# A change to a kernel

A Trainium2 kernel in raw Bass. Each change is traced through the code before it is run; then its result is given, and at the end why.

## The inputs

From the reference program:

~~~python
kernel_name = 'mk_metaformer_d4_conv_nchw256_r4_7f9c5d'
~~~

The reference program's inputs, by name, type and shape:

~~~text
x: float32 [2, 64, 64, 64]
L0_conv_Wa: float32 [64, 64]
L0_conv_ba: float32 [64]
L0_conv_Wb: float32 [64, 64]
L0_conv_bb: float32 [64]
L0_conv_Wg: float32 [64, 64]
L0_conv_bg: float32 [64]
L0_conv_Wo: float32 [64, 64]
L0_conv_bo: float32 [64]
L0_ffn_router_w: float32 [8, 64]
L0_ffn_w1: float32 [8, 64, 64]
L0_ffn_b1: float32 [8, 64]
L0_ffn_w2: float32 [8, 64, 64]
L0_ffn_b2: float32 [8, 64]
L1_conv_w: float32 [8, 72, 8]
L1_conv_b: float32 [64]
L1_ffn_W_gat: float32 [64, 16]
L1_ffn_att_src: float32 [4, 4]
L1_ffn_att_dst: float32 [4, 4]
L1_ffn_b_gat: float32 [16]
L1_ffn_ln_gamma: float32 [16]
L1_ffn_ln_beta: float32 [16]
L1_ffn_W1: float32 [4, 64, 128]
L1_ffn_b1: float32 [4, 128]
L1_ffn_W2: float32 [4, 128, 64]
L1_ffn_b2: float32 [4, 64]
L1_ffn_edge_index: int32 [2, 262144]
L2_conv_qkv_w: float32 [192, 64]
L2_conv_qkv_b: float32 [192]
L2_conv_dwc_w: float32 [64, 1, 5, 5]
L2_conv_dwc_b: float32 [64]
L2_conv_norm_w: float32 [64]
L2_conv_proj_w: float32 [64, 64]
L2_conv_proj_b: float32 [64]
L2_ffn_Wg: float32 [64, 8]
L2_ffn_bg: float32 [8]
L2_ffn_W1: float32 [8, 64, 256]
L2_ffn_b1: float32 [8, 256]
L2_ffn_W2: float32 [8, 256, 64]
L2_ffn_b2: float32 [8, 64]
L3_conv_dw_weight: float32 [64, 1, 7, 7]
L3_conv_dk_w1: float32 [16, 64]
L3_conv_dk_b1: float32 [16]
L3_conv_dk_w2: float32 [196, 16]
L3_conv_dk_b2: float32 [196]
L3_conv_cg_w1: float32 [16, 64]
L3_conv_cg_b1: float32 [16]
L3_conv_cg_w2: float32 [64, 16]
L3_conv_cg_b2: float32 [64]
L3_ffn_router_w: float32 [8, 64]
L3_ffn_w1: float32 [8, 64, 64]
L3_ffn_b1: float32 [8, 64]
L3_ffn_w2: float32 [8, 64, 64]
L3_ffn_b2: float32 [8, 64]
~~~

## The kernel

This version passes the check below. Parts that the changes do not touch are left out, as marked.

~~~python
from contextlib import ExitStack
import concourse.bass as bass
from concourse import mybir
F32 = mybir.dt.float32
I32 = mybir.dt.int32
BF16 = mybir.dt.bfloat16
ALU = mybir.AluOpType
ACT = mybir.ActivationFunctionType
AX = mybir.AxisListType.X
P = 128
B, C, IMG = 2, 64, 64
TOK = B * IMG * IMG
NT = TOK // P
TPB = NT // B
# ... lines 15 to 23 left out
HEADS, GE = 4, 4
TAPS = 32
ROW = HEADS * GE + HEADS
ACC = ROW + HEADS
# ... lines 28 to 30 left out
def program(nc, d, out, scratch, stages):
    with ExitStack() as ctx:
        def sb(name, shape, dt=F32, c=ctx):
            return c.enter_context(nc.sbuf_tensor(name, shape, dt))
        def sem(name):
            return ctx.enter_context(nc.semaphore(name))
# ... lines 37 to 44 left out
        gates = sb("gates", [P, NT, 8])
# ... lines 46 to 58 left out
        W = {}
# ... lines 60 to 62 left out
        def wt(stage, name, shape, dt=F32):
            n = 1
            for s in shape[1:]:
# ... lines 66 to 71 left out
            ap = wmem[r][0:shape[0], at:at + words]
            if dt is not F32:
                ap = ap.bitcast(dt)
            if len(shape) == 3:
                ap = ap.rearrange("p (a b) -> p a b", b=shape[2])
            if len(shape) == 4:
                ap = ap.rearrange("p (a b c) -> p a b c", b=shape[2], c=shape[3])
# ... lines 79 to 83 left out
        def bcast_row(ap, n=P):
            return ap.rearrange("(o n) -> o n", o=1).broadcast_to([n, ap.shape[0]])
# ... lines 86 to 92 left out
        for s in range(8):
# ... lines 94 to 104 left out
            if s in FFN:
# ... lines 106 to 120 left out
                if s == 3:
                    load(s, wt(s, "w_gat", [P, 32]), d["L1_ffn_W_gat"])
                    for n in ("att_src", "att_dst", "b_gat", "ln_gamma", "ln_beta"):
# ... lines 124 to 184 left out
        has = spare(NT)
        start_f = spare(NT)
        start_i = spare(NT, I32)
        end_i = spare(NT, I32)
        part_i = spare(NT, I32)
        part_f = spare(NT)
        cont = spare(NT)
# ... lines 192 to 213 left out
        with region() as r:
            hid = sb("hid", [P, RING, 2, 512], F32, r)
            gate_parts = sb("gate_parts", [P, TPB, 2, 32], BF16, r)
# ... lines 217 to 236 left out
        with region() as r:
            src_i = sb("src_i", [P, EPP + 2 * WIN], I32, r)
            same = pos_all[:, :].bitcast(F32)
            a_dst_e = sb("a_dst_e", [P, EPP, HEADS], F32, r)
            idx_ring = sb("idx_ring", [P, 2, WIN], I32, r)
            rows = sb("rows", [P, 2, WIN, ROW], F32, r)
            h_tok = sb("h_tok", [P, NT, ROW], F32, r)
            a_dst = sb("a_dst", [P, NT, HEADS], F32, r)
            first_i = sb("first_i", [P, 1], I32, r)
            first_f = sb("first_f", [P, 1], F32, r)
            last_dst = sb("last_dst", [P, 2], F32, r)
            prev_dst = sb("prev_dst", [P, 2], F32, r)
            join = sb("join", [P, 2], F32, r)
            last = sb("last", [P, 3, ROW], F32, r)
            last_t = sb("last_t", [ROW, 8, P + 1], F32, r)
            carry = sb("carry", [P, ACC], F32, r)
            carry_b = sb("carry_b", [P, 3, ACC], BF16, r)
            spec_row = sb("spec_row", [P, ROW], F32, r)
            e_spec = sb("e_spec", [P, NT, HEADS], F32, r)
            spec_off = sb("spec_off", [P, NT], F32, r)
            with region() as q:
                dst_i = sb("dst_i", [P, EPP], I32, q)
                dst_f = sb("dst_f", [P, EPP], F32, q)
                sorted_e = packed
            with region() as q:
                z = packed[:, HEADS * GE * WIN:HEADS * GE * WIN + WIN * HEADS].bitcast(F32).rearrange("p (w h) -> p w h", w=WIN)
                e4 = sb("e4", [P, HEADS, WIN], F32, q)
                restart = sb("restart", [P, WIN], F32, q)
                runmax = sb("runmax", [P, 2, HEADS, WIN + 1], F32, q)
                expo = sb("expo", [P, 2, HEADS, WIN], F32, q)
                scale = sb("scale", [P, 2, 2, HEADS, WIN], F32, q)
                msg = packed[:, 0:HEADS * GE * WIN].bitcast(F32).rearrange("p (h e w) -> p h e w", h=HEADS, e=GE)
                sums = sb("sums", [P, 2, WIN, ACC], F32, q)
        with region() as r:
            sb("below_tok_end", [P, EPP + 2 * WIN], F32, r)
# ... lines 272 to 277 stand in the diff
            tmp = sb("tmp", [P, NT, ROW], F32, r)
            sc1 = sb("sc1", [P, NT], F32, r)
            sc2 = sb("sc2", [P, NT], F32, r)
        sems = {}
        def S(name):
            if name not in sems:
                sems[name] = sem(name)
            return sems[name]
        s_gath = [sem("s_gathered0"), sem("s_gathered1")]
        s_yout = [sem("s_sums_out0"), sem("s_sums_out1")]
        sorted_d, start_d, row_d, adst_d, sums_d = (scratch[n] for n in ("sorted", "start", "row", "adst", "sums"))
        MIXERS = (0, 2, 4, 6)
        CONV_ADDS = 33
        last_stage = max(stages)
        def steps(st, name):
            if name in ("centred", "squared", "var", "std", "rstd", "rstd_back", "chan"):
                return 8
            if name == "y_ready":
                return 8 if st in FFN else 0
            if name == "x_sum":
                return 8 if st in (1, 7) else 0
            if name in ("img_low", "img_up"):
                return 8 if st in (2, 4, 6) else 0
            if name == "conv":
                return 16 if st in (2, 4, 6) else 0
            if name == "conv_add":
                return CONV_ADDS if st in (2, 4, 6) else 0
            if name in ("conv_below", "img_zero"):
                return int(st in (2, 4, 6))
            if st not in FFN:
                return 0
            if name in ("up", "hid"):
                return 16 * FFN[st][0] * FFN[st][1] // P
            if name == "down":
                return 8 * FFN[st][0] * FFN[st][1] // P
            if name in ("gate_rows", "gate_rows_t"):
                return 8
            if name in ("spread", "scaled"):
                return 16 * min(FFN[st][0] * FFN[st][1] // P, FFN[st][0])
            if name == "router":
                return 2 * int(st != 3)
            if name in ("gate_parts", "gate_in", "gate_exp"):
                return 2
            return int(name in ("ffn_spread", "parts_clear"))
        def at(st, name):
            return sum(steps(e, name) for e in stages if e < st)
# ... lines 324 to 327 left out
        def group(n):
            return slice(n * 512, (n + 1) * 512)
# ... lines 330 to 364 left out
        def ln_root(a, st, n):
# ... lines 366 to 368 left out
            nc.scalar.activation(r, ln_bank(st, n)[:, 0:P], ACT.Sqrt, bias=eps[:, e:e + 1]).then_inc(S("std"), 1)
        def ln_recip(v, st, n):
            v.wait_ge(S("std"), at(st, "std") + n + 1)
            v.reciprocal(rstd[:, n % 2, :], rstd[:, n % 2, :]).then_inc(S("rstd"), 1)
# ... lines 373 to 412 left out
        def ffn_tensor(pe, st):
# ... lines 414 to 419 left out
            def up(i):
# ... lines 421 to 425 left out
                for b in range(2):
                    h = slice(b * C, (b + 1) * C)
# ... lines 428 to 436 left out
            def spread(s):
# ... lines 438 to 442 left out
                for b in range(2):
                    r = slice(32 * b, 32 * b + 3 * E)
# ... lines 445 to 447 left out
            def down(i):
                n, k = divmod(i, NH)
                if k == 0:
                    if n >= 1:
                        pe.wait_ge(S("y_ready"), at(st, "y_ready") + n)
                    for j in range(3):
                        for b in range(2):
                            r = slice(32 * b, 32 * b + 3 * E)
# ... lines 456 to 491 left out
        def ffn_scalar(a, st):
            E, HD, _ = FFN[st]
            NH = E * HD // P
            def gate_exp(h):
                m = gs[1][:, h * TPB:(h + 1) * TPB]
                a.wait_ge(S("gate_in"), at(st, "gate_in") + h + 1)
                nc.scalar.activation(m, m, ACT.Exp).then_inc(S("gate_exp"), 1)
# ... lines 499 to 528 left out
        def gate_vector(v, link, st):
            E = FFN[st][0]
            n = TPB * E
            order = (order8 if E == 8 else order4)[:, :].unsqueeze(1).broadcast_to([P, TPB, E])
            def part(g, h):
                return g[:, h * n:(h + 1) * n].rearrange("p (t e) -> p t e", e=E)
            def each(g, h):
                return gs[g][:, h * TPB:(h + 1) * TPB]
            def bc(m):
                return m.unsqueeze(2).broadcast_to([P, TPB, E])
            def largest(h):
# ... lines 540 to 542 left out
                else:
                    v.wait_ge(S("router"), at(st, "router") + h + 1)
                    values = bank[4 + h][:, 0:n].rearrange("p (t e) -> p t e", e=E)
                    if st == 5:
                        link(v.tensor_tensor(d, values, W[st, "bg"].unsqueeze(1).broadcast_to([P, TPB, E]), ALU.add))
                        values = d
                link(v.tensor_reduce(each(0, h), values, AX, ALU.max))
                link(v.tensor_tensor(d, values, bc(each(0, h)), ALU.subtract))
                link(v.scalar_tensor_tensor(eq, d, 0.0, order, ALU.is_ge, ALU.mult))
                link(v.tensor_reduce(each(2, h), eq, AX, ALU.max))
                link(v.tensor_tensor(one, eq, bc(each(2, h)), ALU.is_equal))
                link(v.scalar_tensor_tensor(rest, one, 2 * NEG, d, ALU.mult, ALU.add))
                link(v.tensor_reduce(each(0, h), rest, AX, ALU.max))
                link(v.tensor_copy(each(1, h), each(0, h)))
                v.sem_inc(S("gate_in"), 1)
            def second(h):
# ... lines 559 to 561 left out
                link(v.tensor_reduce(each(2, h), eq, AX, ALU.max))
                link(v.tensor_tensor(two, eq, bc(each(2, h)), ALU.is_equal))
            def shares(h):
# ... lines 565 to 567 left out
                link(v.reciprocal(each(3, h), each(3, h)))
# ... lines 569 to 572 left out
                parts = gate_parts[:, h * TPB // 2:(h + 1) * TPB // 2, :, :].rearrange("p t b e -> p (t b) e")
                for i in range(3):
                    link(v.tensor_copy(parts[:, :, i * E:(i + 1) * E], G))
                    if i < 2:
                        link(v.tensor_tensor(G, G, parts[:, :, i * E:(i + 1) * E], ALU.subtract))
# ... lines 578 to 584 left out
        def ffn_spread(v, link, st):
# ... lines 586 to 592 left out
            link(v.tensor_copy(W[st, "spread"].rearrange("p (e w) -> p e w", w=w), expert_of.unsqueeze(2).broadcast_to([C, E, w])))
            for i in range(3):
                link(v.tensor_copy(b2_parts[:, i, :], b2))
                if i < 2:
                    link(v.tensor_tensor(b2, b2, b2_parts[:, i, :], ALU.subtract))
            link(v.memset(gate_parts[:, :, :, 3 * E:32], 0.0))
            v.sem_inc(S("ffn_spread"), 1)
        def ffn_vector(v, link, st, meanwhile=None):
# ... lines 601 to 613 left out
            for s in range(8 * NS + 8 // KS + 1):
# ... lines 615 to 622 left out
                if s < 8 * NS:
                    for b in range(2):
# ... lines 625 to 627 left out
                        v.tensor_tensor(blocks, blocks, bank[4 + b][:, :].unsqueeze(1).broadcast_to([P, KS, 512]), ALU.mult).then_inc(S("scaled"), 1)
                if behind(2) is not None:
                    ready(behind(2))
                if st != 7:
                    if behind(6) is not None:
                        ln_recip(v, st + 1, behind(6))
                    if behind(8) is not None:
                        n = behind(8)
                        ln_scale(v, st + 1, n)
                        if st == 5:
                            v.wait_ge(S("chan"), at(6, "chan") + n + 1)
                            v.tensor_reduce(pool8[:, n:n + 1], n_pair[:, group(n)], AX, ALU.add).then_inc(S("s6_pool8"), 1)
# ... lines 640 to 731 left out
        def conv_vector(v, link, st, between=None, after=None):
# ... lines 733 to 854 left out
        def l0_vector(v, link):
            v.wait_ge(*weights_in(0))
            x = x_pair[:, :].rearrange("p (h w) -> p h w", w=IMG)
            link(v.tensor_tensor(x, x, W[0, "bo"].unsqueeze(1).broadcast_to([P, IMG, IMG]), ALU.add))
# ... lines 859 to 862 left out
            for b in range(B):
                for g in range(8 * b, 8 * b + 8):
# ... lines 865 to 868 left out
                    v.tensor_tensor(b_h[:, c0:c0 + 8, :], bank[g % 2][C:P, :].rearrange("p (i l) -> p i l", l=C),
                                    W[0, "bb"][C:P].unsqueeze(1).broadcast_to([C, 8, C]), ALU.add).then_inc(S("s0_b"), 1)
# ... lines 871 to 884 left out
        def l2_tensor(pe):
            pe.wait_ge(*weights_in(4))
            for n in range(8):
                pe.wait_ge(S("chan"), at(4, "chan") + n + 1)
                for g in (2 * n, 2 * n + 1):
                    if g >= 2:
                        pe.wait_ge(S("s4_qkv"), g - 1)
                    for t in range(2):
                        for b in range(B):
                            r = slice(b * C, (b + 1) * C)
# ... lines 895 to 899 left out
                for b in range(B):
                    r = slice(b * C, (b + 1) * C)
                    m = nc.tensor.matmul(bank[4 + n % 2][r, :], W[4, "qkv"][r, 2 * C:], n_pair[r, group(n)], start=True, stop=True)
                m.then_inc(S("s4_v_t"), 1)
            def between(g):
                if g >= 8:
# ... lines 906 to 909 left out
                    for t in range(4):
                        T = 2 * (4 * n + t)
                        m = nc.tensor.transpose(bank[4 + n % 2][:, t * P:(t + 1) * P], sq_tok[:, T:T + 2, :].rearrange("p b c -> p (b c)"), ident[:, :])
                    m.then_inc(S("s4_q_t"), 1)
                if g == 12:
                    pe.wait_ge(S("s4_k"), 2)
                    for b in range(B):
                        for t in range(TPB):
                            m = nc.tensor.matmul(bank[6][b * C:(b + 1) * C, 0:C + 1], k_tok[:, 2 * t + b, :], v_tok[:, 2 * t + b, :], start=(t == 0), stop=(t == TPB - 1))
# ... lines 919 to 924 left out
            def att(n):
# ... lines 926 to 928 left out
                for t in range(4):
                    for b in range(B):
                        r = slice(b * C, (b + 1) * C)
# ... lines 932 to 941 left out
            def proj(n):
# ... lines 943 to 945 left out
                for b in range(B):
                    r = slice(b * C, (b + 1) * C)
# ... lines 948 to 959 left out
        def feature(j):
            kind, h = FEATURES[j]
            part = slice(h * TPB, (h + 1) * TPB)
            return kind, h, (k_tok if kind == "k" else q_tok)[:, part, :], sq_tok[:, part, :], ssq[:, int(kind == "q"), part]
        def features_scalar(a, i):
# ... lines 965 to 972 left out
            if 3 <= i < 7:
                kind, b, _, _, w = feature(i - 3)
                a.wait_ge(S(f"s4_{kind}_ssq"), b + 1)
                nc.scalar.activation(w, w, ACT.Sqrt).then_inc(S(f"s4_{kind}_norm"), 1)
        def features_vector(v, link, g):
            if 1 <= g < 5:
                kind, b, _, u, w = feature(g - 1)
                v.wait_ge(S(f"s4_{kind}_sq"), b + 1)
                link(v.tensor_reduce(w, u, AX, ALU.add))
                v.sem_inc(S(f"s4_{kind}_ssq"), 1)
            if 4 <= g < 8:
# ... lines 984 to 986 left out
                link(v.reciprocal(w, w))
                link(v.tensor_tensor(t if kind == "k" else u, t, w.unsqueeze(2).broadcast_to([P, TPB, C]), ALU.mult))
                v.sem_inc(S(f"s4_{kind}"), 1)
        def l2_scalar(a):
# ... lines 991 to 1002 left out
            for k in range(15):
                if k < 8:
                    T = slice(8 * k, 8 * k + 8)
                    a.wait_ge(S("s4_att"), k + 1)
                    nc.scalar.activation(q_tok[:, T, :], k_tok[:, T, :], ACT.Square).then_inc(S("s4_att_sq"), 1)
                if 0 <= k - 1 < 8:
                    w = ssq[:, 1, 8 * (k - 1):8 * k]
                    a.wait_ge(S("s4_att_ms"), k)
                    nc.scalar.activation(w, w, ACT.Sqrt).then_inc(S("s4_att_rms"), 1)
# ... lines 1012 to 1016 left out
        def l2_vector(v, link):
            v.wait_ge(*weights_in(4))
            link(v.memset(qkv_tok[:, :, 3 * C:], 1.0))
            link(v.tensor_tensor(W[4, "conv"], W[4, "proj"].unsqueeze(1).broadcast_to([P, 18, C]),
                                 W[4, "dwc"].unsqueeze(2).broadcast_to([P, 18, C]), ALU.mult))
            v.sem_inc(S("s4_conv_w"), 1)
            bias = W[4, "qkv_b"].unsqueeze(1).unsqueeze(1).broadcast_to([P, 2, 2, 3 * C])
# ... lines 1024 to 1043 left out
            def evacuate(n):
# ... lines 1045 to 1049 left out
                link(v.reciprocal(w, w))
                v.tensor_tensor(dst, src[:, :, :, 0:C], w.unsqueeze(3).broadcast_to([P, 4, 2, C]), ALU.mult).then_inc(S("s4_att"), 1)
            def mean_square(n):
                w = ssq[:, 1, 8 * n:8 * n + 8]
                v.wait_ge(S("s4_att_sq"), n + 1)
                link(v.tensor_reduce(w, q_tok[:, 8 * n:8 * n + 8, :], AX, ALU.add))
                v.tensor_scalar(w, w, 1.0 / C, 1e-5, ALU.mult, ALU.add).then_inc(S("s4_att_ms"), 1)
            def normed(n):
# ... lines 1058 to 1060 left out
                link(v.reciprocal(w, w))
                v.tensor_tensor(att_flat[:, n % 2, :].rearrange("p (t c) -> p t c", c=C), t, w.unsqueeze(2).broadcast_to([P, 8, C]), ALU.mult).then_inc(S("s4_att_done"), 1)
# ... lines 1063 to 1078 left out
        def l3_tensor(pe):
            pe.wait_ge(*weights_in(6))
            pe.wait_ge(S("s6_pool"), 1)
            for i, w in enumerate(("dk_w1", "cg_w1")):
                for b in range(B):
                    r = slice(b * C, (b + 1) * C)
# ... lines 1085 to 1109 left out
        def l3_vector(v, link):
            v.wait_ge(S("s6_pool8"), 8)
            link(v.tensor_reduce(pooled[:, :], pool8[:, :], AX, ALU.add))
# ... lines 1113 to 1115 left out
            link(v.tensor_copy(hid_rep[:, :, :], hid16[:, 0, :].unsqueeze(2).broadcast_to([16, B, P])))
# ... lines 1117 to 1120 left out
            for h in range(2):
                p = slice(h * C, (h + 1) * C)
# ... lines 1123 to 1131 left out
            for b in range(B):
                some = fused[:, b, :].rearrange("p (x n) -> p x n", x=4)[:, 0:3, 0:6]
                link(v.tensor_tensor(diag[:, b, :, :].rearrange("p (x n) c -> p x n c", x=4)[:, 0:3, 0:6, :],
                                     ident2[:, :].unsqueeze(1).unsqueeze(1).broadcast_to([P, 3, 6, C]),
                                     some.unsqueeze(3).broadcast_to([P, 3, 6, C]), ALU.mult))
# ... lines 1137 to 1142 left out
            for b in range(B):
                p = slice(b * C, (b + 1) * C)
# ... lines 1145 to 1158 left out
        def split_position(v, step, pos, part, tmp, tmp_i):
            quot, rest, off = tmp
# ... lines 1161 to 1165 left out
            step(v.tensor_tensor(part, part, off, ALU.subtract))
# ... lines 1167 to 1176 left out
        def graph_tensor(pe):
            for t in range(TPB):
# ... lines 1179 to 1183 left out
            nc.tensor.transpose(bank[3][0:NT, 0:P], part_f[:, :], ident[:, :]).then_inc(S("s3_lists_t"), 1)
            for q in range(16):
                pe.wait_ge(S("s3_list_rows"), 1)
                if q >= 4:
                    pe.wait_ge(S("s3_list_of"), q - 3)
                nc.tensor.matmul(bank[4 + q % 4][:, :], ones_b[0:NT, :], list_rows[:, q * 512:(q + 1) * 512], start=True, stop=True).then_inc(S("s3_list_t"), 1)
            pe.wait_ge(S("s3_last"), 1)
            for i in range(3):
                m = nc.tensor.transpose(bank[2][0:ROW, i * P:(i + 1) * P], last[:, i, :], ident[:, :])
            m.then_inc(S("s3_last_t"), 1)
            pe.wait_ge(S("s3_across"), 1)
            nc.tensor.transpose(bank[3][:, 0:ROW], last_t[0:ROW, 4, 1:P + 1], ident[0:ROW, 0:ROW])
            nc.tensor.transpose(bank[3][:, 32:32 + ROW], last_t[0:ROW, 0, 1:P + 1], ident[0:ROW, 0:ROW]).then_inc(S("s3_carry_t"), 1)
            pe.wait_ge(S("s3_list_of"), 16)
            pe.wait_ge(S("s3_carry"), 1)
            for q in range(4):
                for T in range(16 * q, 16 * q + 16):
                    for i in range(3):
                        m = nc.tensor.matmul(bank[4 + q][:, T % 16 * ACC:(T % 16 + 1) * ACC], list_of[:, T * P:(T + 1) * P], carry_b[:, i, :], start=(i == 0), stop=(i == 2))
                m.then_inc(S("s3_carried_t"), 1)
        def graph_scalar(a):
            def window(i, b):
                a.wait_ge(S("s3_expo"), 2 * i + b + 1)
                nc.scalar.activation(scale[:, b, :, :, :], expo[:, :, :, :], ACT.Exp).then_inc(S("s3_scale"), 1)
            pairs = pairs_in_use(a)
            with a.Fori(0, NW // 2) as i:
                with a.If(i < pairs):
                    for b in range(2):
                        window(i, b)
            a.wait_ge(S("s3_across_in"), 1)
            nc.scalar.activation(last_t[0:ROW, 2, 1:P + 1], last_t[0:ROW, 1, 1:P + 1], ACT.Exp).then_inc(S("s3_across_exp"), 1)
            nc.scalar.activation(last_t[0:ROW, 3, 1:P + 1], last_t[0:ROW, 5, 1:P + 1], ACT.Exp).then_inc(S("s3_across_exp"), 1)
# ... lines 1216 to 1225 stand in the diff
            v.wait_ge(S("col_iota"), 1)
            link(v.memset(src_i[:, EPP:EPP + 2 * WIN], 0))
            link(v.tensor_scalar(src_i[:, 0:EPP], sorted_e, TOK - 1, None, ALU.bitwise_and))
            link(v.tensor_scalar(dst_i[:, :], sorted_e, 13, None, ALU.logical_shift_right))
            link(v.tensor_scalar(dst_f[:, :], dst_i[:, :], -float(KEY_BASE), None, ALU.add))
            link(v.scalar_tensor_tensor(same[:, :], dst_f[:, :], float(TOK), dst_f[:, :], ALU.is_lt, ALU.mult))
            link(v.scalar_tensor_tensor(same[:, :], col_iota, span[:, 0:1], same[:, :], ALU.is_lt, ALU.mult))
            link(v.tensor_reduce(last_dst[:, 0:1], same[:, :], AX, ALU.max))
            link(v.tensor_copy(last_dst[:, 1:2], last_dst[:, 0:1]))
            v.sem_inc(S("s3_last_dst"), 1)
            link(v.tensor_tensor(same[:, 1:EPP], dst_f[:, 1:EPP], dst_f[:, 0:EPP - 1], ALU.is_equal))
            link(v.tensor_scalar(first_f[:, :], dst_f[:, 0:1], float(TOK - 1), None, ALU.min))
            link(v.tensor_copy(first_i[:, :], first_f[:, :]))
            link(v.tensor_tensor(join[:, 1:2], dst_f[:, 0:1], last_dst[:, 0:1], ALU.is_equal))
            link(v.memset(same[:, 0:1], 0.0))
            v.sem_inc(S("s3_idx_all"), 1)
            for b in range(2):
                link(v.tensor_copy(idx_ring[:, b, :], src_i[:, b * WIN:(b + 1) * WIN]))
                v.sem_inc(S("s3_idx"), 1)
        def places_vector(v, link):
            v.wait_ge(S("starts_t"), 1)
            link(v.tensor_copy(starts, bank[5][:, 256:256 + NB]))
            link(v.tensor_copy(total, bank[5][:, 256 + NB:257 + NB]))
            link(v.tensor_tensor(counted, ends[:, 1:NB + 1], starts, ALU.subtract))
            link(v.tensor_copy(seg_base[:, :], starts[:, 0:NT]))
            link(v.tensor_copy(seg_size[:, :], counted[:, 0:NT]))
            link(v.tensor_copy(spec_n, counted[:, NT:NB]))
            link(v.tensor_scalar(limits, list_w, float(2 * WIN * P), None, ALU.mult))
            link(v.memset(limits[:, 0:1], -1.0))
            link(v.tensor_scalar(limits, limits, total, None, ALU.is_lt))
            link(v.tensor_reduce(span[:, 1:2], limits, AX, ALU.add))
# ... lines 1257 to 1263 left out
            link(v.reciprocal(span[:, 1:2], span[:, 0:1]))
            link(v.tensor_scalar(span[:, 2:3], span[:, 0:1], -1.0, None, ALU.mult))
            link(v.tensor_scalar(span[:, 3:4], span[:, 0:1], -1.0, float(EPP), ALU.mult, ALU.add))
            link(v.tensor_scalar(has[:, :], seg_size[:, :], 0.0, None, ALU.is_gt))
            link(v.tensor_scalar(start_f[:, :], has[:, :], -1.0, -1.0e9, ALU.add, ALU.mult))
# ... lines 1269 to 1276 left out
            link(v.tensor_copy(end_i[:, :], start_f[:, :]))
            link(v.tensor_scalar(cont[:, :], part_f[:, :], span[:, 0:1], None, ALU.mult))
            link(v.tensor_tensor(cont[:, :], seg_base[:, :], cont[:, :], ALU.is_lt))
            link(v.tensor_tensor(cont[:, :], cont[:, :], has[:, :], ALU.mult))
# ... lines 1281 to 1288 left out
        def graph_vector(v, link):
            H16 = HEADS * GE
            def rep(ap, n):
                return ap.unsqueeze(1).broadcast_to([P, NT, n])
            v.wait_ge(*weights_in(3))
            v.wait_ge(S("s3_h_t"), 1)
            for i in range(2):
                link(v.tensor_copy(h_tok[:, :, 0:H16].rearrange("p (b t) f -> p t b f", b=B)[:, 16 * i:16 * i + 16, :, :],
                                   bank[i][:, :].rearrange("p (t b f) -> p t b f", b=B, f=H16)))
            prod16 = a_dst_e[:, 0:NT * GE, :].rearrange("p (t g) h -> p t (g h)", g=GE)
            for att, dst in (("att_src", h_tok[:, :, H16:ROW]), ("att_dst", a_dst[:, :, :])):
                link(v.tensor_tensor(prod16, h_tok[:, :, 0:H16], rep(W[3, att], H16), ALU.mult))
                link(v.tensor_reduce(dst, prod16.rearrange("p t (h g) -> p t h g", g=GE), AX, ALU.add))
            v.sem_inc(S("s3_tok"), 1)
            v.wait_ge(S("s3_lists_t"), 1)
            link(v.tensor_tensor(list_rows.rearrange("t (u p) -> t u p", p=P), bank[3][0:NT, 0:P].unsqueeze(1).broadcast_to([NT, NT, P]),
                                 ident[0:NT, 0:NT].unsqueeze(2).broadcast_to([NT, NT, P]), ALU.mult))
# ... lines 1306 to 1312 left out
            for h in range(HEADS):
# ... lines 1314 to 1317 left out
            def window(i, b, first=False):
# ... lines 1319 to 1327 left out
                step(v.tensor_tensor(z[:, :, :], rows[:, b, :, H16:ROW], a_dst_e[:, at, :], ALU.add))
# ... lines 1329 to 1332 left out
                for h in range(HEADS):
                    step(v.tensor_tensor_scan(runmax[:, b, h, 1:WIN + 1], restart[:, :], e4[:, h, :], runmax[:, prev, h, WIN:WIN + 1], ALU.add, ALU.max))
                step(v.tensor_tensor(expo[:, 0, :, :], runmax[:, b, :, 0:WIN], restart[:, :].unsqueeze(1).broadcast_to([P, HEADS, WIN]), ALU.add))
                step(v.tensor_tensor(expo[:, 0, :, :], expo[:, 0, :, :], runmax[:, b, :, 1:WIN + 1], ALU.subtract))
                step(v.tensor_tensor(expo[:, 1, :, :], e4[:, :, :], runmax[:, b, :, 1:WIN + 1], ALU.subtract))
                v.sem_inc(S("s3_expo"), 1)
                v.wait_ge(S("s3_scale"), g + 1)
                step(v.tensor_tensor(msg[:, :, :, :], rows[:, b, :, 0:H16].rearrange("p c (h t) -> p h t c", t=GE),
                                     scale[:, b, 1, :, :].unsqueeze(2).broadcast_to([P, HEADS, GE, WIN]), ALU.mult))
                if not first:
                    v.wait_ge(s_yout[b], i * 16)
                for f in range(ROW):
                    h = f // GE if f < H16 else f - H16
                    val = msg[:, h, f % GE, :] if f < H16 else scale[:, b, 1, h, :]
                    step(v.tensor_tensor_scan(sums[:, b, :, f], scale[:, b, 0, h, :], val, sums[:, prev, WIN - 1, f:f + 1], ALU.mult, ALU.add))
                step(v.tensor_copy(sums[:, b, :, ROW:ACC].rearrange("p c h -> p h c"), runmax[:, b, :, 1:WIN + 1]))
# ... lines 1349 to 1360 left out
            link(v.tensor_copy(last[:, 0, :], end[:, 0:ROW]))
            link(v.tensor_copy(last[:, 1, 0:H16].rearrange("p (h t) -> p h t", t=GE), end[:, ROW:ACC].unsqueeze(2).broadcast_to([P, HEADS, GE])))
            link(v.tensor_copy(last[:, 1, H16:ROW], end[:, ROW:ACC]))
            link(v.tensor_tensor(join[:, 0:1], join[:, 0:1], join[:, 1:2], ALU.mult))
            link(v.tensor_scalar(join[:, 0:1], join[:, 0:1], -1.0, -NEG, ALU.add, ALU.mult))
            link(v.tensor_copy(last[:, 2, :], join[:, 0:1].broadcast_to([P, ROW])))
            v.sem_inc(S("s3_last"), 1)
            v.wait_ge(S("s3_last_t"), 1)
            R = last_t[0:ROW, :, :]
            src = bank[2][0:ROW, :]
            one = slice(1, P + 1)
            link(v.tensor_copy(R[:, 6, one], src[:, 2 * P:3 * P]))
            link(v.tensor_copy(R[:, 7, one], src[:, P:2 * P]))
            link(v.memset(R[:, 0, 0:1], NEG))
            link(v.tensor_tensor_scan(R[:, 0, one], R[:, 6, one], R[:, 7, one], NEG, ALU.add, ALU.max))
            link(v.tensor_tensor(R[:, 1, one], R[:, 0, 0:P], R[:, 6, one], ALU.add))
            link(v.tensor_tensor(R[:, 1, one], R[:, 1, one], R[:, 0, one], ALU.subtract))
            link(v.tensor_tensor(R[:, 5, one], R[:, 7, one], R[:, 0, one], ALU.subtract))
            v.sem_inc(S("s3_across_in"), 1)
            v.wait_ge(S("s3_across_exp"), 2)
            link(v.tensor_tensor(R[:, 3, one], R[:, 3, one], src[:, 0:P], ALU.mult))
            link(v.tensor_tensor_scan(R[:, 4, one], R[:, 2, one], R[:, 3, one], 0.0, ALU.mult, ALU.add))
            v.sem_inc(S("s3_across"), 1)
            v.wait_ge(S("s3_carry_t"), 1)
            link(v.tensor_copy(carry[:, 0:ROW], bank[3][:, 0:ROW]))
            link(v.tensor_copy(carry[:, ROW:ACC], bank[3][:, 32 + H16:32 + ROW]))
            for i in range(3):
                link(v.tensor_copy(carry_b[:, i, :], carry[:, :]))
                if i < 2:
                    link(v.tensor_tensor(carry[:, :], carry[:, :], carry_b[:, i, :], ALU.subtract))
            v.sem_inc(S("s3_carry"), 1)
            link(v.tensor_tensor(e_self[:, :, :], h_tok[:, :, H16:ROW], a_dst[:, :, :], ALU.add))
            link(v.scalar_tensor_tensor(e_self[:, :, :], e_self[:, :, :], 0.2, e_self[:, :, :], ALU.mult, ALU.max))
            link(v.tensor_scalar(has[:, :], has[:, :], -1.0, -NEG, ALU.add, ALU.mult))
            link(v.tensor_scalar(cont[:, :], cont[:, :], -1.0, -NEG, ALU.add, ALU.mult))
            v.wait_ge(S("s3_spec"), 16)
            link(v.tensor_tensor(e_spec[:, :, :], a_dst[:, :, :], rep(spec_row[:, H16:ROW], HEADS), ALU.add))
# ... lines 1398 to 1455 stand in the diff
            pairs = pairs_in_use(sp)
            sp.wait_ge(S("s3_last_dst"), 1)
            sp.dma_start(prev_dst[1:P, :], last_dst[0:P - 1, :]).then_inc(S("s3_prev_dst"), 16)
            rows_v = row_d.rearrange("(t p) f -> p t f", p=P)
            sp.wait_ge(S("s3_tok"), 1)
            sp.dma_start(rows_v, h_tok[:, :, :]).then_inc(S("s3_tables"), 16)
            sp.dma_start(adst_d.rearrange("(t p) f -> p t f", p=P), a_dst[:, :, :]).then_inc(S("s3_tables"), 16)
            sp.wait_ge(S("s3_tables"), 32)
            sp.dma_start(spec_row[:, :], row_d[TOK - 1:TOK, :].broadcast_to([P, ROW])).then_inc(S("s3_spec"), 16)
            sp.wait_ge(S("s3_starts"), 16 * NT)
            sp.dma_start(a_dst_e[:, :, :].rearrange("p j h -> p (j h)"), start_d.rearrange("(p j) h -> p (j h)", p=P)).then_inc(S("s3_starts_in"), 16)
            out_v = sums_d.rearrange("(p j) f -> p j f", p=P)
            with sp.Fori(0, NW // 2) as i:
                with sp.If(i < pairs):
                    for b in range(2):
                        sp.wait_ge(S("s3_sums"), 2 * i + b + 1)
                        sp.dma_start(out_v[:, bass.ds((2 * i + b) * WIN, WIN), :], sums[:, b, :, :]).then_inc(s_yout[b], 16)
        def graph_pool(g):
            def at(ap):
                return bass.IndirectOffsetOnAxis(ap=ap, axis=0)
            g.wait_ge(S("places"), 1)
            g.wait_ge(S("s3_tok"), 1)
            for T in range(NT):
                g.indirect_dma_start(out=start_d[:, :], out_offset=at(start_i[:, T:T + 1]), in_=a_dst[:, T, :], in_offset=None,
                                     bounds_check=EDGES - 1, oob_is_err=False).then_inc(S("s3_starts"), 16)
            g.wait_ge(S("s3_tables"), 32)
            g.wait_ge(S("s3_idx_all"), 1)
            for b in range(2):
                g.wait_ge(S("s3_idx"), b + 1)
                g.sem_inc(S("s3_pool_go"), 1)
                for c in range(WIN):
                    g.indirect_dma_start(out=rows[:, b, c, :], out_offset=None, in_=row_d[:, :], in_offset=at(idx_ring[:, b, c:c + 1])).then_inc(s_gath[b], 16)
            g.wait_ge(S("s3_starts_in"), 16)
            g.indirect_dma_start(out=a_dst_e[:, 0, :], out_offset=None, in_=adst_d[:, :], in_offset=at(first_i[:, 0:1])).then_inc(S("s3_adst"), 16)
            pairs = pairs_in_use(g)
            with g.Fori(1, NW // 2) as i:
                with g.If(i < pairs):
                    for b in range(2):
                        g.wait_ge(S("s3_idx"), 2 * i + b + 1)
                        g.sem_inc(S("s3_pool_go"), 1)
                        for c in range(WIN):
                            g.indirect_dma_start(out=rows[:, b, c, :], out_offset=None, in_=row_d[:, :], in_offset=at(idx_ring[:, b, c:c + 1])).then_inc(s_gath[b], 16)
            for b in range(2):
                g.wait_ge(s_yout[b], pairs * 16)
                g.sem_inc(S("s3_pool_go"), 1)
            for T in range(NT):
                g.indirect_dma_start(out=tok_end[:, T, :], out_offset=None, in_=sums_d[:, :], in_offset=at(end_i[:, T:T + 1])).then_inc(S("s3_tok_end"), 16)
        HALF = EPP // 2
        ADDRESS = {**{i: i for i in range(7)}, 8: 7, 9: 8, 10: 9, 7: 10}
        def address(bit):
            return ADDRESS[bit] if bit < 11 else bit - 11
        def lanes(buf, fixed):
            names, sizes, index, free, shown = [], {}, [slice(None)], 0, []
            for bit in range(10, -2, -1):
                if bit in fixed or bit < 0:
                    if free:
                        shown.append((f"f{bit + 1}", 1 << free))
                        free = 0
                    if bit >= 0:
                        shown.append((f"b{bit}", 2))
                else:
                    free += 1
            for name, n in shown:
                names.append(name)
                sizes[name] = n
                index.append(fixed[int(name[1:])] if name[0] == "b" else slice(None))
            ap = buf.rearrange(f"p ({' '.join(names)}) -> p {' '.join(names)}", **sizes)
            return ap[tuple(index)]
        def sort_steps():
            for k in range(1, KEY_BITS + 1):
                if k > 11:
                    yield "turn", k, None, None
                    for h in range(2):
                        for bit in range(k - 1, 10, -1):
                            yield "step", k, bit, h
                        yield "half", k, None, h
                    yield "turn", k, None, None
                    for h in range(2):
                        for bit in (10, 9, 8):
                            yield "step", k, bit, h
                    rest, halves = (range(7, 1, -1), (1, 0)) if k < KEY_BITS else (range(7, 0, -1), (0,))
# ... lines 1537 to 1548 left out
        BLANKS = EPP * ACC // (NT * C)
# ... lines 1550 to 1556 left out
        def sort_sync(sp):
# ... lines 1558 to 1562 left out
            sums_v = sums_d.rearrange("e f -> (e f)").rearrange("(i p n) -> i p n", i=BLANKS, p=C)
# ... lines 1564 to 1567 left out
        def sort_pool(g):
# ... lines 1569 to 1580 left out
            for h in range(2):
                p = slice(h * C, (h + 1) * C)
# ... lines 1583 to 1589 left out
            g.tensor_tensor(centre[:, :], ident[:, :], centre[:, :], ALU.subtract).then_inc(S("c_ready"), 1)
# ... lines 1591 to 1594 left out
            for h in range(2):
                p = slice(h * C, (h + 1) * C)
# ... lines 1597 to 1603 left out
            def at(ap):
                return bass.IndirectOffsetOnAxis(ap=ap, axis=0)
# ... lines 1606 to 1608 left out
            for n in range(NB):
                g.indirect_dma_start(out=blocks[:, n, :], out_offset=None, in_=sorted_d[:, :], in_offset=at(found_i[:, n:n + 1])).then_inc(S("block_in"), 16)
# ... lines 1611 to 1614 left out
            for w in range(8):
                g.indirect_dma_start(out=sorted_e[:, 8 * WIN * w:8 * WIN * (w + 1)].bitcast(F32), out_offset=None, in_=runs, in_offset=at(list_i[:, w:w + 1])).then_inc(S("list_in"), 16)
            g.wait_ge(*done(2))
            g.iota(col_iota, pattern=[[1, EPP]], base=0, channel_multiplier=0, allow_small_or_imprecise_dtypes=True).then_inc(S("col_iota"), 1)
        def sort_tensor(pe):
            n = 0
            at = 0
            for kind, k, bit, h in sort_steps():
                if kind == "half":
                    pe.wait_ge(S("sort_half"), n + 1)
                    for c in range(8):
                        col = slice(h * HALF + c * P, h * HALF + (c + 1) * P)
# ... lines 1627 to 1661 left out
        def sort_vector(v, link):
# ... lines 1663 to 1676 left out
            link(v.tensor_copy(spread_out[:, :, :].rearrange("p t (b c) -> p t b c", b=2),
                               ident[:, :].rearrange("p (t s) -> p t s", t=4)[:, :, 0:2].unsqueeze(3).broadcast_to([P, 4, 2, C])))
# ... lines 1679 to 1684 left out
            for kind, k, bit, h in sort_steps():
                if kind == "step" and k == 8 and bit == 7:
                    v.wait_ge(S("std"), 8)
                    v.reciprocal(rstd0[:, :, :], rstd0[:, :, :]).then_inc(S("rstd"), 8)
# ... lines 1689 to 1756 left out
            for c in range(8):
                v.tensor_scalar(below[:, c, :], iota_d[:, :], first_b[:, c:c + 1], None, ALU.is_gt).then_inc(S("below"), 1)
                if c == 0:
                    v.wait_ge(S("sub_shifted"), 1)
                    link(v.tensor_tensor(sub_step[:, :, :], sub_tab[:, :, :], bank[7][:, 0:P].rearrange("p (i n) -> p i n", i=2), ALU.subtract))
                    v.sem_inc(S("sub_step"), 1)
            for c in range(8):
                part = slice(16 * c, 16 * c + 16)
                subs = psum[:, (2 * c) % 6 * 512:(2 * c) % 6 * 512 + 1024].rearrange("p (t n) -> p t n", n=64)
                v.wait_ge(S("below_t"), c + 1)
                link(v.tensor_tensor(sub_lt[:, :, :], subs[:, :, 1:64], bound_d[:, part].unsqueeze(2).broadcast_to([P, 16, 63]), ALU.is_lt))
                link(v.tensor_reduce(counted[:, part], sub_lt[:, :, :], AX, ALU.add))
# ... lines 1769 to 1774 left out
        def count_before(v, link):
            rows_k = keys[:, :, :].rearrange("p a (n s) -> p (a n) s", s=SUBS)
            b = bound.bitcast(F32).unsqueeze(2).broadcast_to([P, NB, SUBS])
            link(v.tensor_tensor(rows_k, rows_k, b, ALU.is_lt))
            link(v.tensor_reduce(counted, rows_k, AX, ALU.add))
# ... lines 1780 to 1786 left out
        def _(sp):
# ... lines 1788 to 1806 left out
            for n in range(8):
                part = slice(n * 512, (n + 1) * 512)
# ... lines 1809 to 1856 left out
            def link(ins):
                chain[0] += 1
                ins.then_inc(S("vector_chain"), 1)
                v.wait_ge(S("vector_chain"), chain[0])
# ... lines 1861 to 1876 left out
def layouts(inputs):
# ... lines 1878 to 1882 left out
    for n in ("L0_ffn", "L1_ffn", "L2_ffn", "L3_ffn"):
# ... lines 1884 to 1887 left out
        d[n + "_b1"] = c(b1.reshape(-1, P).T)
        E = b2.shape[0]
# ... lines 1890 to 1896 left out
    def twice(w):
        out = np.zeros((2, w.shape[0], 2, w.shape[1]), w.dtype)
        for b in range(2):
            out[b, :, b] = w
        return out.reshape(2 * w.shape[0], -1)
    for n in ("L0_ffn", "L3_ffn"):
        d[n + "_router"] = twice(d.pop(n + "_router_w").T)
# ... lines 1904 to 1907 left out
    def kernel_pairs(taps):
        k = taps.shape[0]
        pairs = (k + 1) // 2
        both = np.zeros((2, taps.shape[2], pairs, pairs, 2) + taps.shape[3:], taps.dtype)
# ... lines 1912 to 1914 left out
        return both.reshape((2 * taps.shape[2], pairs * pairs, -1))
# ... lines 1916 to 1921 left out
    d["L2_qkv_wT"] = c(d.pop("L2_conv_qkv_w").T)
    d["L2_proj_wT"] = c(d.pop("L2_conv_proj_w").T)
    d["L2_dwc_taps"] = kernel_pairs(d.pop("L2_conv_dwc_w")[:, 0].transpose(1, 2, 0)).reshape(P, -1)
    d["L3_dw_taps"] = kernel_pairs(d.pop("L3_conv_dw_weight")[:, 0].transpose(1, 2, 0)).reshape(P, -1)
    d["L3_dk_w1T"] = c(d.pop("L3_conv_dk_w1").T)
    d["L3_cg_w1T"] = c(d.pop("L3_conv_cg_w1").T)
    d["L3_cg_w2T"] = c(d.pop("L3_conv_cg_w2").T)
    def dyn_pairs(a):
        a = a.reshape(4, 7, 7, -1)
        both = np.zeros((4, 2, 4, 4, 2, a.shape[-1]), a.dtype)
# ... lines 1932 to 1934 left out
        return c(both.reshape(8 * TAPS, -1).T)
# ... lines 1936 to 1939 left out
def kernel(**inputs):
# ... lines 1941 to 1945 left out
    d = {n[3:]: nc.dram_tensor(n, a.shape, mybir.dt.from_np(a.dtype), kind="ExternalInput").ap() for n, a in arrays.items()}
    out = nc.dram_tensor("out", (B, C, IMG, IMG), F32, kind="ExternalOutput").ap()
    scratch = {n: nc.dram_tensor("scratch_" + n, s, F32, kind="Internal").ap() for n, s in (
        ("start", (EDGES, HEADS)), ("row", (TOK, ROW)), ("adst", (TOK, HEADS)),
        ("sums", (EDGES, ACC)))}
# ... lines 1951 to 1954 left out
~~~

## The check

Each version is built for the chip and then run in the instruction-level simulator with its race detector on. The run must end, and the outputs must be finite and agree with the reference within bounds. A version can fail by a data race, a semaphore race, a deadlock, NaN or inf, wrong values, a read of memory that it has not written, or a refusal by the build. The simulator fills memory that was never written with NaN and refuses most reads of bytes that still belong to an earlier tile.

## Change 1, to the kernel above

~~~diff
--- before.py
+++ after.py
@@ -272,6 +272,7 @@
             tok_end = sb("tok_end", [P, NT, ACC], F32, r)
             tok_carry = sb("tok_carry", [P, NT, ACC], F32, r)
             m_all = sb("m_all", [P, NT, HEADS], F32, r)
+            m_rest = sb("m_rest", [P, NT, HEADS], F32, r)
             e_self = sb("e_self", [P, NT, HEADS], F32, r)
             wgt = sb("wgt", [P, 4, NT, HEADS], F32, r)
             agg = sb("agg", [P, NT, ROW], F32, r)
@@ -1216,10 +1217,14 @@
             for q in range(4):
                 a.wait_ge(S("s3_carried_t"), q + 1)
                 nc.scalar.copy(tok_carry[:, 16 * q:16 * q + 16, :], bank[4 + q][:, 0:16 * ACC].rearrange("p (t f) -> p t f", f=ACC)).then_inc(S("s3_tok_carry"), 1)
-            a.wait_ge(S("s3_merge_in"), 1)
-            nc.scalar.activation(wgt[:, :, :, :], wgt[:, :, :, :], ACT.Exp).then_inc(S("s3_merge_exp"), 1)
-            a.wait_ge(S("s3_score_var"), 1)
-            nc.scalar.activation(sc2[:, :], sc2[:, :], ACT.Sqrt).then_inc(S("s3_score_std"), 1)
+            a.wait_ge(S("s3_rest_in"), 1)
+            nc.scalar.activation(wgt[:, 1:4, :, :], wgt[:, 1:4, :, :], ACT.Exp).then_inc(S("s3_rest_exp"), 1)
+            for u in range(2):
+                T = slice(u * TPB, (u + 1) * TPB)
+                a.wait_ge(S("s3_merge_in"), u + 1)
+                nc.scalar.activation(wgt[:, 0:2, T, :], wgt[:, 0:2, T, :], ACT.Exp).then_inc(S("s3_merge_exp"), 1)
+                a.wait_ge(S("s3_score_var"), u + 1)
+                nc.scalar.activation(sc2[:, T], sc2[:, T], ACT.Sqrt).then_inc(S("s3_score_std"), 1)
         def lists_vector(v, link):
             link(v.memset(prev_dst[:, :], -1.0))
             v.wait_ge(S("list_in"), 16 * 8)
@@ -1398,58 +1403,68 @@
             link(v.scalar_tensor_tensor(e_spec[:, :, :], e_spec[:, :, :], 0.2, e_spec[:, :, :], ALU.mult, ALU.max))
             link(v.tensor_scalar(spec_off[:, :], spec_n, 0.0, None, ALU.is_gt))
             link(v.tensor_scalar(spec_off[:, :], spec_off[:, :], -1.0, -NEG, ALU.add, ALU.mult))
-            v.wait_ge(S("s3_tok_end"), 16 * NT)
             v.wait_ge(S("s3_tok_carry"), 4)
             def bc4(ap):
-                return ap.unsqueeze(2).broadcast_to([P, NT, HEADS])
-            link(v.tensor_tensor(wgt[:, 0, :, :], tok_end[:, :, ROW:ACC], bc4(has[:, :]), ALU.add))
-            link(v.tensor_tensor(wgt[:, 1, :, :], tok_carry[:, :, ROW:ACC], bc4(cont[:, :]), ALU.add))
-            link(v.tensor_tensor(m_all[:, :, :], wgt[:, 0, :, :], wgt[:, 1, :, :], ALU.max))
-            link(v.tensor_tensor(m_all[:, :, :], m_all[:, :, :], e_self[:, :, :], ALU.max))
-            link(v.tensor_tensor(wgt[:, 3, :, :], e_spec[:, :, :], bc4(spec_off[:, :]), ALU.add))
-            link(v.tensor_tensor(m_all[:, :, :], m_all[:, :, :], wgt[:, 3, :, :], ALU.max))
-            link(v.tensor_tensor(wgt[:, 3, :, :], wgt[:, 3, :, :], m_all[:, :, :], ALU.subtract))
-            link(v.tensor_tensor(wgt[:, 0, :, :], wgt[:, 0, :, :], m_all[:, :, :], ALU.subtract))
-            link(v.tensor_tensor(wgt[:, 1, :, :], wgt[:, 1, :, :], m_all[:, :, :], ALU.subtract))
-            link(v.tensor_tensor(wgt[:, 2, :, :], e_self[:, :, :], m_all[:, :, :], ALU.subtract))
-            v.sem_inc(S("s3_merge_in"), 1)
-            v.wait_ge(S("s3_merge_exp"), 1)
+                return ap.unsqueeze(2).broadcast_to([P, ap.shape[1], HEADS])
             def weigh(out, src, w, ones_too=True):
+                n = w.shape[1]
                 link(v.tensor_tensor(out[:, :, 0:H16].rearrange("p t (h g) -> p t h g", g=GE), src[:, :, 0:H16].rearrange("p t (h g) -> p t h g", g=GE),
-                                     w.unsqueeze(3).broadcast_to([P, NT, HEADS, GE]), ALU.mult))
+                                     w.unsqueeze(3).broadcast_to([P, n, HEADS, GE]), ALU.mult))
                 if ones_too:
                     link(v.tensor_tensor(out[:, :, H16:ROW], src[:, :, H16:ROW], w, ALU.mult))
                 else:
                     link(v.tensor_copy(out[:, :, H16:ROW], w))
-            weigh(agg, tok_end, wgt[:, 0, :, :])
-            weigh(tmp, tok_carry, wgt[:, 1, :, :])
-            link(v.tensor_tensor(agg[:, :, :], agg[:, :, :], tmp[:, :, :], ALU.add))
+            link(v.tensor_tensor(wgt[:, 1, :, :], tok_carry[:, :, ROW:ACC], bc4(cont[:, :]), ALU.add))
+            link(v.tensor_tensor(m_rest[:, :, :], wgt[:, 1, :, :], e_self[:, :, :], ALU.max))
+            link(v.tensor_tensor(wgt[:, 3, :, :], e_spec[:, :, :], bc4(spec_off[:, :]), ALU.add))
+            link(v.tensor_tensor(m_rest[:, :, :], m_rest[:, :, :], wgt[:, 3, :, :], ALU.max))
+            link(v.tensor_tensor(wgt[:, 1, :, :], wgt[:, 1, :, :], m_rest[:, :, :], ALU.subtract))
+            link(v.tensor_tensor(wgt[:, 2, :, :], e_self[:, :, :], m_rest[:, :, :], ALU.subtract))
+            link(v.tensor_tensor(wgt[:, 3, :, :], wgt[:, 3, :, :], m_rest[:, :, :], ALU.subtract))
+            v.sem_inc(S("s3_rest_in"), 1)
+            v.wait_ge(S("s3_rest_exp"), 1)
+            weigh(agg, tok_carry, wgt[:, 1, :, :])
             weigh(tmp, h_tok, wgt[:, 2, :, :], False)
             link(v.tensor_tensor(agg[:, :, :], agg[:, :, :], tmp[:, :, :], ALU.add))
             link(v.tensor_tensor(wgt[:, 3, :, :], wgt[:, 3, :, :], bc4(spec_n), ALU.mult))
             weigh(tmp, rep(spec_row[:, :], ROW), wgt[:, 3, :, :], False)
             link(v.tensor_tensor(agg[:, :, :], agg[:, :, :], tmp[:, :, :], ALU.add))
-            den = agg[:, :, H16:ROW]
-            link(v.tensor_scalar(den, den, 1e-16, None, ALU.add))
-            link(v.reciprocal(den, den))
-            A = agg[:, :, 0:H16]
-            A4 = A.rearrange("p t (h g) -> p t h g", g=GE)
-            link(v.tensor_tensor(A4, A4, den.unsqueeze(3).broadcast_to([P, NT, HEADS, GE]), ALU.mult))
-            link(v.tensor_tensor(A, A, rep(W[3, "b_gat"], H16), ALU.add))
-            link(v.tensor_reduce(sc1[:, :], A, AX, ALU.add))
-            link(v.tensor_scalar(sc1[:, :], sc1[:, :], 1.0 / H16, None, ALU.mult))
-            link(v.tensor_tensor(A, A, sc1[:, :].unsqueeze(2).broadcast_to([P, NT, H16]), ALU.subtract))
-            T16 = tmp[:, :, 0:H16]
-            link(v.tensor_tensor(T16, A, A, ALU.mult))
-            link(v.tensor_reduce(sc2[:, :], T16, AX, ALU.add))
-            link(v.tensor_scalar(sc2[:, :], sc2[:, :], 1.0 / H16, 1e-5, ALU.mult, ALU.add))
-            v.sem_inc(S("s3_score_var"), 1)
-            v.wait_ge(S("s3_score_std"), 1)
-            link(v.reciprocal(sc2[:, :], sc2[:, :]))
-            link(v.tensor_tensor(A, A, sc2[:, :].unsqueeze(2).broadcast_to([P, NT, H16]), ALU.mult))
-            link(v.tensor_tensor(A, A, rep(W[3, "ln_gamma"], H16), ALU.mult))
-            link(v.tensor_tensor(A, A, rep(W[3, "ln_beta"], H16), ALU.add))
-            link(v.tensor_reduce(gates[:, :, 4:8], A.rearrange("p t (h g) -> p t g h", g=GE), AX, ALU.add))
+            for u in range(2):
+                T = slice(u * TPB, (u + 1) * TPB)
+                n = TPB
+                def per(ap, m):
+                    return ap.unsqueeze(1).broadcast_to([P, n, m])
+                v.wait_ge(S("s3_tok_end"), 16 * TPB * (u + 1))
+                link(v.tensor_tensor(wgt[:, 0, T, :], tok_end[:, T, ROW:ACC], bc4(has[:, T]), ALU.add))
+                link(v.tensor_tensor(m_all[:, T, :], wgt[:, 0, T, :], m_rest[:, T, :], ALU.max))
+                link(v.tensor_tensor(wgt[:, 0, T, :], wgt[:, 0, T, :], m_all[:, T, :], ALU.subtract))
+                link(v.tensor_tensor(wgt[:, 1, T, :], m_rest[:, T, :], m_all[:, T, :], ALU.subtract))
+                v.sem_inc(S("s3_merge_in"), 1)
+                v.wait_ge(S("s3_merge_exp"), u + 1)
+                weigh(tmp[:, T, :], tok_end[:, T, :], wgt[:, 0, T, :])
+                weigh(agg[:, T, :], agg[:, T, :], wgt[:, 1, T, :])
+                link(v.tensor_tensor(agg[:, T, :], agg[:, T, :], tmp[:, T, :], ALU.add))
+                den = agg[:, T, H16:ROW]
+                link(v.tensor_scalar(den, den, 1e-16, None, ALU.add))
+                link(v.reciprocal(den, den))
+                A = agg[:, T, 0:H16]
+                A4 = A.rearrange("p t (h g) -> p t h g", g=GE)
+                link(v.tensor_tensor(A4, A4, den.unsqueeze(3).broadcast_to([P, n, HEADS, GE]), ALU.mult))
+                link(v.tensor_tensor(A, A, per(W[3, "b_gat"], H16), ALU.add))
+                link(v.tensor_reduce(sc1[:, T], A, AX, ALU.add))
+                link(v.tensor_scalar(sc1[:, T], sc1[:, T], 1.0 / H16, None, ALU.mult))
+                link(v.tensor_tensor(A, A, sc1[:, T].unsqueeze(2).broadcast_to([P, n, H16]), ALU.subtract))
+                T16 = tmp[:, T, 0:H16]
+                link(v.tensor_tensor(T16, A, A, ALU.mult))
+                link(v.tensor_reduce(sc2[:, T], T16, AX, ALU.add))
+                link(v.tensor_scalar(sc2[:, T], sc2[:, T], 1.0 / H16, 1e-5, ALU.mult, ALU.add))
+                v.sem_inc(S("s3_score_var"), 1)
+                v.wait_ge(S("s3_score_std"), u + 1)
+                link(v.reciprocal(sc2[:, T], sc2[:, T]))
+                link(v.tensor_tensor(A, A, sc2[:, T].unsqueeze(2).broadcast_to([P, n, H16]), ALU.mult))
+                link(v.tensor_tensor(A, A, per(W[3, "ln_gamma"], H16), ALU.mult))
+                link(v.tensor_tensor(A, A, per(W[3, "ln_beta"], H16), ALU.add))
+                link(v.tensor_reduce(gates[:, T, 4:8], A.rearrange("p t (h g) -> p t g h", g=GE), AX, ALU.add))
             val = gt[0][:, 0:NT * 4].rearrange("p (t b e) -> p t b e", b=B, e=4)
             link(v.tensor_scalar(val, gates[:, :, 4:8].rearrange("p (b t) e -> p t b e", b=B), 1.0 / HEADS, None, ALU.mult))
         def graph_sync(sp):
~~~

### Trace

1. The diff, hunk by hunk.
   - Allocation: adds `m_rest` `[P, NT, HEADS]` F32 between `m_all` and `e_self`. This moves `e_self`, `wgt`, `agg`, `tmp`, `sc1` and `sc2` up by 64·4·4 = 1024 bytes.
   - `graph_scalar`: one Exp over `wgt[:, 1:4]` (`s3_rest_in` → `s3_rest_exp`). Then, twice, an Exp over `wgt[:, 0:2, T, :]` and a Sqrt over `sc2[:, T]`, with waits u+1.
   - `graph_vector`: the wait `s3_tok_end >= 16 * NT` goes. The carry, self and special parts are merged first into `agg` under the maximum `m_rest`. A loop over two halves of TPB tokens then waits `s3_tok_end >= 16 * TPB * (u + 1)`, merges `tok_end`, normalises and writes `gates[:, T, 4:8]`.

2. Numbers. TOK = 2·64·64 = 8192, NT = 64, TPB = 32, ROW = 20, ACC = 24. The sort works on 11 column bits (`address(bit)` splits at 11, and each half has 8 blocks of P columns), so EPP = 2048.

3. Does the shift push a buffer onto a live one? After `below_tok_end`, the overlay holds in words 1536 + 1536 + 256 + 256 + 256 + 1024 + 1280 + 1280 + 64 + 64 = 7552. In the overlaid region `src_i` has the padding's size, and `a_dst_e` follows with EPP·4 = 8192 words. If allocation follows declaration order, all of the overlay lies in `a_dst_e`, short of `h_tok`, `a_dst`, `spec_row` and `e_spec`, which are still needed. The last use of `a_dst_e` is in the windows, earlier on the vector queue and wrapped in `step`. No new overlap appears.

4. Is everything written before its first read? `wgt[:, 1]` comes from `tok_carry`, after `v.wait_ge(S("s3_tok_carry"), 4)`. `m_rest` is written by the max of `wgt[:, 1]` and `e_self`. `wgt[:, 2]` and `wgt[:, 3]` are written before `v.sem_inc(S("s3_rest_in"), 1)`. The scalar Exp covers planes 1 to 3 only, so plane 0, still unwritten then, is not touched. In the loop plane 0 and plane 1 at T are both rewritten before `s3_merge_in`. Every read finds written data, provided that `tok_end` has landed.

5. Do the ScalarE/VectorE handshakes balance? `s3_rest_in` goes to 1 and is waited at 1. `s3_merge_in` is 1 then 2, waited at u+1; `s3_merge_exp`, `s3_score_var` and `s3_score_std` likewise. Scalar order is Exp rest, Exp 0, Sqrt 0, Exp 1, Sqrt 1. Vector order is rest_in, merge 0, var 0, merge 1, var 1. `s3_tok_carry` is produced before scalar waits on `s3_rest_in`, so there is no cycle. Each of vector's increments follows a linked instruction, whose completion vector has waited for.

6. Is the arithmetic the same? First stage: each weight is exp(e − m_rest). Second stage: `wgt[:, 1, T]` = m_rest − m_all, so the old sum is scaled by exp(m_rest − m_all) and `tok_end` by exp(own + has − m_all). The product equals the old weights. Because m_rest ≥ e_self is finite and m_all ≥ m_rest, exponents are at most 0. `weigh(agg[:, T, :], agg[:, T, :], ...)` scales features and the denominator columns alike, element by element in place. The denominator gains 1e-16 only after that, as before.

7. Shapes. `bc4` now takes `ap.shape[1]`: 64 for `cont`, `spec_off` and `spec_n`, 32 for `has[:, T]`. `weigh` takes n = `w.shape[1]`: 64 and then 32. `per` broadcasts `[P, 32, m]`. `val` reads all 64 of `gates` after both halves. All operands are in SBUF and F32. That closes.

8. The moved wait. The producer is
   `for T in range(NT): g.indirect_dma_start(out=tok_end[:, T, :], ...).then_inc(S("s3_tok_end"), 16)`.
   64 DMAs on the Pool queue all raise one semaphore, and no wait stands between them. The old wait was for 16·64 = 1024, the total, reachable only when every DMA has posted everything. The new first wait is for 16·32 = 512. Must 512 mean that T = 0..31 have landed?

9. Testing that by hand. Each DMA is spread over engines, and every engine's last descriptor posts a +1. The Trainium skill's DMA page states that on SWDGE all 16 engines post the +1, that the engines finish independently, and that nothing orders DMAs across the 16. Suppose fifteen engines are through T = 0..32 and one is through T = 0..16 only. The count is then 15·33 + 17 = 512. The wait is met although that engine's part of T = 17..31 has not landed. The same page warns of exactly this: with two DMAs in flight on one semaphore, a wait for the earlier one's multiple can be filled by the later one's early completions, and it advises one semaphore per in-flight slot.

10. Does some other line close it? All `s3_tok_end` DMAs are issued back to back after `g.wait_ge(s_yout[b], pairs * 16)`, and Pool does not wait for vector between T = 31 and T = 32. So increments of T = 32..63 are in flight while vector waits at 512. The vector waits on `s3_tok_carry` and `s3_rest_exp` concern TensorE and ScalarE work, not these gathers. Nothing printed orders the second half's increments after the first wait.

11. Compare the other shared gather semaphores. `s3_starts` is waited at 16·NT, `list_in` at 16·8, `s3_tables` at 32: all totals. Window gathers alternate between `s_gath[0]` and `s_gath[1]`. The wait at 512 is thus the printed exception. The second, at 1024, is a total and sound.

12. Consequence. The first read after the wait is `tok_end[:, T, ROW:ACC]` at T = 0..31, possibly against DMA writes still in flight. The fault is first that the wait at 512 may be met by differing sets of increments; unordered reads of `tok_end` follow from it. A simulator that retires one queue's DMAs strictly in order might show right values, but a detector that looks for order would still find none.

13. Weighing. Space, shapes, arithmetic and handshakes hold. The one fault is the mid-stream wait on a semaphore raised by 64 DMAs in flight. Since the wait is ambiguous by construction, a report of a semaphore race is the likeliest first failure; a data race on `tok_end` is the second reading, and a pass remains if queue order is credited as completion order.

Verdict before the run: it fails with a semaphore race (chance of passing: 17 in 100).

### Result

The version failed with a semaphore race.

~~~text
SemaphoreRace: DVE (I-11384) waits for semaphore $140 s3_tok_end >= 512, which can be met by Pool (I-1325) (incremented it to 16), Pool (I-1328) (incremented it to 32), Pool (I-1331) (incremented it to 48), Pool (I-1334) (incremented it to 64), Pool (I-1337) (incremented it to 80), Pool (I-1340) (incremented it to 96), Pool (I-1343) (incremented it to 112), Pool (I-1346) (incremented it to 128), Pool (I-1349) (incremented it to 144), Pool (I-1352) (incremented it to 160), Pool (I-1355) (incremented it to 176), Pool (I-1358) (incremented it to 192), Pool (I-1361) (incremented it to 208), Pool (I-1364) (incremented it to 224), Pool (I-1367) (incremented it to 240), Pool (I-1370) (incremented it to 256), Pool (I-1373) (incremented it to 272), Pool (I-1376) (incremented it to 288), Pool (I-1379) (incremented it to 304), Pool (I-1382) (incremented it to 320), Pool (I-1385) (incremented it to 
~~~

## Trying a fix

Steps 8 to 10 already name this fault. DVE (I-11384) waits for `s3_tok_end` ($140) at 512, which is 16 * TPB; the Pool gathers listed up to the cut, 16 to 320 and on, share that semaphore with those for T = 32..63. Each half needs its own.

~~~diff
--- before.py
+++ after.py
@@ -1435,5 +1435,5 @@
                 def per(ap, m):
                     return ap.unsqueeze(1).broadcast_to([P, n, m])
-                v.wait_ge(S("s3_tok_end"), 16 * TPB * (u + 1))
+                v.wait_ge(S(f"s3_tok_end{u}"), 16 * TPB)
                 link(v.tensor_tensor(wgt[:, 0, T, :], tok_end[:, T, ROW:ACC], bc4(has[:, T]), ALU.add))
                 link(v.tensor_tensor(m_all[:, T, :], wgt[:, 0, T, :], m_rest[:, T, :], ALU.max))
@@ -1515,5 +1515,5 @@
                 g.sem_inc(S("s3_pool_go"), 1)
             for T in range(NT):
-                g.indirect_dma_start(out=tok_end[:, T, :], out_offset=None, in_=sums_d[:, :], in_offset=at(end_i[:, T:T + 1])).then_inc(S("s3_tok_end"), 16)
+                g.indirect_dma_start(out=tok_end[:, T, :], out_offset=None, in_=sums_d[:, :], in_offset=at(end_i[:, T:T + 1])).then_inc(S(f"s3_tok_end{T // TPB}"), 16)
         HALF = EPP // 2
         ADDRESS = {**{i: i for i in range(7)}, 8: 7, 9: 8, 10: 9, 7: 10}
~~~

Each semaphore is now raised by exactly 32 gathers and waited for at 512, its total, so increments of T = 32..63 cannot fill the first wait. Both halves are still waited for before their rows are read. One more semaphore is taken. A left-out line that waits on the old name would deadlock, and the shifted overlay or the earlier writes to `agg` could reveal a hidden race; neither looks likely. Chance of passing: 88 in 100.

The patched version passed the check.

The run confirms, in the check and not on a chip, that separate totals for the two halves remove the race and that no second fault was hidden behind it. The patch cures the fault: the first half still starts without waiting for the second half's gathers, so nothing of the change is given up except one more semaphore. No left-out line deadlocked on the old name, which settles that doubt of the forecast. The printed code shows no other place to mend.

## Why change 1 failed

The rule comes from the message and from the Trainium skill's DMA page: the engines of a DMA finish independently, so a count on a semaphore that DMAs in flight share says which have landed only when it is their total. The old wait, `16 * NT`, was that total. The page reports stale data on trn2 from this, so a chip would be exposed too; this kernel on a chip was not run.

The trace in hindsight. The forecast was right, and steps 8 to 10 decide the case. Step 3 rested on left-out lines and on a guess about allocation order ("If allocation follows declaration order"), and EPP = 2048 in step 2 comes from indirect evidence. The patched version has the same `m_rest` placement and passed, so the result settles that doubt for the check. Step 11's "printed exception" holds among the shared semaphores that it lists, but not all of those count gathers: `s3_starts` is raised by scatters to `start_d`, and `s3_tables` by two plain stores.

To carry over. When a wait for a whole batch of DMAs is split into waits for parts, check for each wait that no DMA that it does not count can fill its count. Either each part has its own semaphore and waits for that semaphore's total, or the later part's increments are ordered after the earlier wait or after the increments that it counts. Otherwise a partial count on a shared semaphore does not say which DMAs have landed.
